# A change to a kernel

A Trainium2 kernel in raw Bass. Each change is traced through the code before it is run; then its result is given, and at the end why.

## The inputs

The reference program's inputs, by name, type and shape:

~~~text
L0_attn_x: float32 [8, 256, 128]
L0_attn_Wq: float32 [128, 128]
L0_attn_Wk: float32 [128, 128]
L0_attn_Wv: float32 [128, 128]
L0_attn_Wo: float32 [128, 128]
L0_attn_lq1: float32 [8]
L0_attn_lk1: float32 [8]
L0_attn_lq2: float32 [8]
L0_attn_lk2: float32 [8]
L0_ffn_Wr: float32 [128, 8]
L0_ffn_br: float32 [8]
L0_ffn_W1: float32 [8, 128, 512]
L0_ffn_b1: float32 [8, 512]
L0_ffn_g1: float32 [8, 512]
L0_ffn_be1: float32 [8, 512]
L0_ffn_W2: float32 [8, 512, 128]
L0_ffn_b2: float32 [8, 128]
L0_ffn_g2: float32 [8, 128]
L0_ffn_be2: float32 [8, 128]
~~~

## The kernel

This version passes the check below. Parts that the changes do not touch are left out, as marked.

~~~python
from contextlib import ExitStack
import math
import concourse.bass as bass
from concourse import mybir
F32 = mybir.dt.float32
BF16 = mybir.dt.bfloat16
I32 = mybir.dt.int32
U32 = mybir.dt.uint32
ALU = mybir.AluOpType
ACT = mybir.ActivationFunctionType
X = mybir.AxisListType.X
P = 128
BATCH, SEQ, DIM = 8, 256, 128
TOK = BATCH * SEQ
TT = TOK // P
NE, TOPK, FF = 8, 2, 512
FC = FF // P
SLOT_TILES = TOPK * TOK // P + NE - 1
PAIRS = (SLOT_TILES + 1) // 2
# ... lines 20 to 31 left out
LATE = PAIRS - 2
# ... lines 33 to 35 left out
AHEAD = 6
TABLES = (0, 2 * AHEAD, SLOT_TILES)
# ... lines 38 to 40 left out
class Steps:
    def __init__(self, eng, sem, n=0):
        self.eng, self.sem, self.n = eng, sem, n
    def __call__(self, ins):
        self.begin(ins)
        self.settle()
    def begin(self, ins):
        ins.then_inc(self.sem, 1)
        self.n += 1
    def settle(self):
        self.eng.wait_ge(self.sem, self.n)
class LoopSteps:
# ... lines 53 to 56 left out
    def __call__(self, ins):
        self.begin(ins)
        self.settle()
    def begin(self, ins):
        ins.then_inc(self.sem, 1)
        self.n += 1
    def settle(self):
        self.eng.wait_ge(self.sem, self.base + self.n)
class RunSteps(LoopSteps):
    def start(self, base, n=0):
        pass
def build(nc, x, Wq, Wk, Wv, Wo, lq1, lk1, lq2, lk2, Wr, br, W1, b1, g1, be1, W2, b2, g2, be2, out, stages=("f1", "at", "f2")):
    with ExitStack() as ctx:
# ... lines 70 to 73 left out
        banks = ctx.enter_context(nc.psum_tensor("bank", [P, 8, 512], F32))
        bank = [banks[:, i, :] for i in range(8)]
# ... lines 76 to 113 left out
        before = sb("before", [P, P], BF16)
# ... lines 115 to 173 left out
        hT = sb("hT", [P, 2, 2, FF])
        st1 = sb("st1", [P, 2, 2, 6])
        mv1 = sb("mv1", [P, 2, 2, 2])
        sd1 = sb("sd1", [P, 2, 2])
        r1 = sb("r1", [P, 2, 2])
        yy = sb("yy", [P, 2, 2, DIM])
# ... lines 180 to 227 left out
        cmat = hT[:, 0, 1, 0:P]
        qk = hT[:, 0, 0, :].rearrange("p (a u d) -> p a u d", a=2, u=2)
        part = hT[:, 1].bitcast(BF16).rearrange("p j f -> p (j f)")[:, 0:3 * 4 * DIM].rearrange("p (j w e) -> p j w e", j=3, w=2)
# ... lines 231 to 259 left out
        names = {"f1": "xnst oh slotp", "f2": "base pos sc"}
        common = ("mv sd xn xnTp xnTc lgp top gexp picked rankp slot eid "
                  "xg0 xg1 xg2 xg3 xTp xTc h relu bn mv1 sq1 hTp hTc A ya mv2 sq2 yz yf yst0 yst1 "
                  "dest yld0 yld1 pcomb comb lstep gsum gTp gTc be2 be2a")
        sems = {k: {n: sem(f"{k}_{n}") for n in f"{names[k]} {common}".split()} for k in stages if k != "at"}
# ... lines 265 to 271 left out
        def first_row(t, k):
            u = TOPK * t + k
            return sems["f1"][f"xg{u}"], 16 * len(range(u, SLOT_TILES, 4)) + 16
        def loads(b):
            ring = (sems["f2"]["yld0"], sems["f2"]["yld1"], sems["f1"]["dest"], s_ld_w2)
            return ring[b % 4], 16 * (b // 4 + 1) + (16 if b % 4 == 3 else 0)
        def moe_sync(sp, S, first):
# ... lines 279 to 281 left out
            if first:
                for p in range(PAIRS):
# ... lines 284 to 287 left out
                    if p % 2 == 1 and p // 2 <= NE:
                        empty_rows(sp, sems["f2"], p // 2)
# ... lines 290 to 294 left out
            sp.wait_ge(S["yst0"], 16 * PAIRS)
            sp.wait_ge(S["yst1"], 16 * (SLOT_TILES - PAIRS))
# ... lines 297 to 319 left out
        def scattered(q):
            semaphore, rows_before = (first_row(0, 0), (sems["f2"]["sc"], 0))[q]
# ... lines 322 to 324 left out
        def empty_rows(sp, S, e):
# ... lines 326 to 329 left out
            sp.dma_start(xr_dram[e * TOK:e * TOK + n * P, :].rearrange("(p c) w -> p (c w)", p=P), row_buf[1][:, 0:n * ROW]
                         ).then_inc(sems["f1"]["xnst"], 16)
        def second_copies(sp, S, d):
            sp.wait_ge(S["xn"], 2 * d + 2)
            sp.wait_ge(sems["f1"]["xnst"], EMPTIED + 16 * d)
            r = rows_of[d // 4][:, 2 * (d % 4):2 * (d % 4) + 2, :, 0:DIM]
            sp.dma_start(r[:, :, 1, :], r[:, :, 0, :]).then_inc(sems["f1"]["xnst"], 16)
# ... lines 337 to 343 left out
        def scatter_ready(pool, S, t):
            pool.wait_ge(S["pos"], 2 * (t // 2) + 2)
            pool.wait_ge(S["xn"], t + 1)
            if t == 0:
                pool.wait_ge(sems["f1"]["xnst"], EMPTIED)
            if t == HALF:
                pool.wait_ge(S["base"], 6)
        def scatter_copy(pool, t, k):
            if k and t < 12:
                pool.wait_ge(sems["f1"]["xnst"], EMPTIED + 16 * (t // 2 + 1))
# ... lines 354 to 357 left out
        def moe_gpsimd(pool, S, first):
            if not first:
                tiles = [range(min(2, SLOT_TILES - 2 * p)) for p in range(PAIRS)]
# ... lines 361 to 386 left out
                for p in range(2, PAIRS):
                    outgoing(p)
                    if p + 4 < PAIRS:
# ... lines 390 to 400 left out
            tiles = [range(min(2, SLOT_TILES - 2 * p)) for p in range(PAIRS)]
# ... lines 402 to 407 left out
            F = sems["f2"]
# ... lines 409 to 414 left out
            for p in range(PAIRS - 4):
# ... lines 416 to 436 left out
        def bias_rows(pool):
            st = Steps(pool, s_mask, NMASK)
            left, parts = lg[:, 0, :], picked
            st(pool.tensor_copy(parts[:, 0, :], brb[:]))
            st(pool.tensor_tensor(left, brb[:], parts[:, 0, :], ALU.subtract))
            st(pool.tensor_copy(parts[:, 1, :], left))
            st(pool.tensor_tensor(left, left, parts[:, 1, :], ALU.subtract))
            st(pool.tensor_copy(parts[:, 2, :], left))
# ... lines 445 to 490 left out
        def batch_best(dve, S, step, d):
            dve.wait_ge(S["lgp"], d + 1)
            o = routing_banks(d)[1]
            for j in range(2):
                step.begin(dve.max(best8[:, 2 * d + j, :], o[:, j * NE:(j + 1) * NE]))
        def batch_places(dve, S, step, d):
            o = routing_banks(d)[1]
            step.settle()
            for j in range(2):
                step.begin(dve.max_index(place8[:, 2 * d + j, :], best8[:, 2 * d + j, :], o[:, j * NE:(j + 1) * NE]))
        def batch_marks(dve, S, step, d):
            step.settle()
# ... lines 503 to 515 left out
            elif d < BATCH - 1:
                step(total)
            else:
                total.then_inc(S["base"], 1)
        def batch_slots(dve, S, step, d):
            dve.wait_ge(S["rankp"], d + 1)
            t2 = slice(2 * d, 2 * d + 2)
            if d in COUNTED:
                step.begin(dve.tensor_scalar(ntile_i[0:1], count_bank(COUNTED.index(d))[0:1], float(P - 1) if d == BATCH - 1 else 0.0, None, ALU.add))
            dve.tensor_tensor(gmix[:, :, t2, :], oh[:, :, t2, :],
                              routing_banks(d)[2].rearrange("p (a e) -> p a e", a=2)[:, None].to_broadcast([P, TOPK, 2, NE]),
                              ALU.mult).then_inc(S["pos"], 1)
            dve.wait_ge(S["pos"], 2 * d + 1)
            with nc.allow_low_precision(reason="one whole number and zeros"):
                dve.tensor_reduce(slot2[:].rearrange("p (k t) -> p k t", k=TOPK)[:, :, t2], gmix[:, :, t2, :], X, ALU.add).then_inc(S["pos"], 1)
        def turned_slot(g):
            return xnT[:, g % 3] if g % 3 < 2 else xg
        def turn_bank(g):
            return bank[(0, 1, 3, 4)[g]]
        def logit_bank(h):
            return bank[(2, 5)[h]]
        def own_rows(act, h):
            act.wait_ge(s_wmix, h + 1)
            for a in range(4):
                e = 4 * h + a
                last = act.activation(wmix[0:16, e * DIM:(e + 1) * DIM], bank[6 + h][0:16, a * DIM:(a + 1) * DIM], ACT.Copy,
                                      scale=mask16[:, e:e + 1])
            last.then_inc(s_mixed, 1)
        def own_bias(act, a, b):
            for t in range(a, b):
                last = act.activation(be2x[:, t, :], be2p[:], ACT.Copy, scale=own_t[:, t:t + 1])
            last.then_inc(s_be2x, 1)
        def deviations(act, S, g, n=2):
            a, b = n * g, n * g + n
            act.wait_ge(S["mv"], b)
# ... lines 551 to 556 stand in the diff
                act.wait_ge(S["xTp"], m + 1)
                if not (isinstance(m, int) and m < 2):
                    act.wait_ge(S["h"], m - 1)
                act.activation(xT[:, u, 0:k, :], x_at[:, 0:k * P].rearrange("p (j e) -> p j e", j=k), ACT.Copy, bias=1.0).then_inc(S["xTc"], 1)
            def relu(m, u, k=2):
                act.wait_ge(S["h"], m + 1)
                if not (isinstance(m, int) and m < 2):
                    act.wait_ge(S["hTp"], m - 1)
                    act.wait_ge(S["bn"], m - 1)
                act.activation(hh[:, u, 0:k, :], banks[:, h_at[u]:h_at[u] + k, :], ACT.Relu).then_inc(S["relu"], 1)
            def copy_hT(n, u, k=2):
                act.wait_ge(S["hTp"], n + 1)
                if not (isinstance(n, int) and n < 2):
                    act.wait_ge(S["A"], n - 1)
                act.copy(hT[:, u, 0:k, :], banks[:, 5:5 + k, :]).then_inc(S["hTc"], 1)
            def sqrt1(m, u, k=2):
                act.wait_ge(S["mv1"], m + 1)
                act.activation(sd1[:, u, 0:k], mv1[:, u, 0:k, 1], ACT.Sqrt, bias=eps_c[:]).then_inc(S["sq1"], 1)
            def sqrt2(m, u, k=2):
                act.wait_ge(S["mv2"], m + 1)
                act.activation(sd2[:, u, 0:k], mv2[:, u, 0:k, 1], ACT.Sqrt, bias=eps_c[:]).then_inc(S["sq2"], 1)
            def finish(m, u, k=2):
                act.wait_ge(S["yz"], m + 1)
                if not (isinstance(m, int) and m < 2):
                    act.wait_ge(S[f"yst{u}"], (m - u) * (8 if first else 16))
                for j in range(k):
                    last = act.activation(yo[:, u, j, :], yz[:, u, j, :], ACT.Copy, scale=r2[:, u, j:j + 1])
                last.then_inc(S["yf"], 1)
            return copy_xT, relu, copy_hT, sqrt1, sqrt2, finish
        def moe_scalar(act, S, first):
            if first:
                act.activation(spad, eps_c[:], ACT.Sqrt)
            if first:
                deviations(act, S, 0, 4)
                for g in range(1, 4):
                    deviations(act, S, g, 4)
                    turned_rows(act, S, g - 1, first)
                    if g == 1:
                        act.wait_ge(s_cols, 1)
                        act.copy(cols[:], bank[6][:, 0:96]).then_inc(s_colc, 1)
                        act.wait_ge(s_cols, 2)
                        act.copy(be2p[:], bank[7][:, 0:DIM]).then_inc(s_colc, 1)
                turned_rows(act, S, 3, first)
                hidden_weights_back(act, range(0, 3))
                act.wait_ge(s_ld_w2, 16)
                w2g = w2c[:].rearrange("p (a d) -> p a d", d=DIM)
                w2v = w2s[:].rearrange("p a c d -> p (a c) d")
                def scaled(h):
                    for a in range(16 * h, 16 * h + 16):
                        last = act.activation(w2g[:, a, :], w2v[:, a, :], ACT.Copy, scale=cols[:, a:a + 1])
                    last.then_inc(s_w2g, 1)
                scaled(0)
                hidden_weights_back(act, range(3, 6))
                scaled(1)
                act.wait_ge(S["top"], 1)
                act.activation(gden[:], mw[:], ACT.Exp).then_inc(S["gexp"], 1)
                act.wait_ge(A["lam"], 1)
                act.activation(lam_e[:], lam_s[:], ACT.Exp).then_inc(A["lame"], 1)
                act.activation(spad, eps_c[:], ACT.Sqrt)
                act.wait_ge(s_const, NCONST)
                own_rows(act, 0)
                hidden_weights_back(act, range(6, 8))
            def gates_turned():
                act.wait_ge(S["gTp"], 1)
                act.copy(gsT[:], gates_bank(first)).then_inc(S["gTc"], 1)
# ... lines 622 to 638 stand in the diff
                def own_b2(h):
                    act.wait_ge(s_b2m, h + 1)
                    act.copy(b2p[:, 512 * h:512 * h + 512], bank[6 + h][:]).then_inc(s_mixed, 1)
                own_b2(0)
                relu(0, 0)
# ... lines 644 to 652 stand in the diff
                    body(i * 2 + u, u)
            left = [min(2, max(0, SLOT_TILES - 2 * p)) for p in range(PAIRS + 2)]
            for n in range(PAIRS - 4, PAIRS):
                body(n, n % 2, kx=left[n + 2], kh=left[n + 1], k=left[n])
                if n >= LATE and first:
# ... lines 658 to 663 stand in the diff
                gates_turned()
                gate_diagonals(act, (4, 5, 12, 13))
        def turn_rows(pe, S, g, first):
            pe.wait_ge(S["xn"], 4 * g + 4)
            for j in range(4):
                last = pe.transpose(turn_bank(g)[:, j * P:(j + 1) * P], xn[:, 4 * g + j, :], ident[:])
            last.then_inc(S["xnTp"], 1)
        def logits(pe, S, g, first):
            pe.wait_ge(S["xnTc"], g + 1)
            for j in range(4):
                t = 4 * g + j
                last = pe.matmul(logit_bank(g // 2)[:, t * NE:(t + 1) * NE], turned_slot(g)[:, j, :], wrs[:], start=True, stop=True)
            last.then_inc(S["lgp"], 1)
        def tensor_pair(pe, S):
            x_at, h_at = pair_banks(S)
            def turn_x(m, i, u, k=2):
                if not (isinstance(m, int) and m == 0):
                    pe.wait_ge(S["xTc"], m)
                for j in range(k):
                    pe.wait_ge(S[f"xg{2 * u + j}"], i * 16 + 16)
                    last = pe.transpose(x_at[:, j * P:j * P + P], xg[:, 2 * u + j, :], ident[:])
                last.then_inc(S["xTp"], 1)
            def hidden(m, u, es):
                pe.wait_ge(S["xTc"], m + 1)
                if h_at[0] == h_at[1]:
                    if not (isinstance(m, int) and m == 0):
                        pe.wait_ge(S["relu"], m)
                elif not (isinstance(m, int) and m < 2):
                    pe.wait_ge(S["relu"], m - 1)
                for j, e in enumerate(es):
                    last = pe.matmul(bank[h_at[u] + j][:], xT[:, u, j, :], w1s[:, bass.ds(e * FF, FF)], start=True, stop=True)
                last.then_inc(S["h"], 1)
            def turn_h(n, u, k=2):
                pe.wait_ge(S["relu"], n + 1)
                if not (isinstance(n, int) and n == 0):
                    pe.wait_ge(S["hTc"], n)
                for j in range(k):
                    for c in range(FC):
                        last = pe.transpose(bank[5 + j][:, c * P:c * P + P], hh[:, u, j, c * P:(c + 1) * P], ident[:])
# ... lines 703 to 713 stand in the diff
        def moe_tensor(pe, S, first):
            def keep_warm(n, bk):
                for _ in range(n):
                    pe.matmul(bank[bk][:], ones16[:], iota_rep[:, 0:64, :].rearrange("p a b -> p (a b)"), start=True, stop=True)
            if first:
                turn_rows(pe, S, 0, first)
                pe.wait_ge(s_ld_w, 16 * 7)
                pe.wait_ge(s_const, N_REP)
                pe.transpose(bank[6][:, 0:96], rows, ident[0:96, 0:96]).then_inc(s_cols, 1)
                pe.matmul(bank[7][:, 0:DIM], rep8[:], be2r[:], start=True, stop=True).then_inc(s_cols, 1)
                pe.wait_ge(s_const, N_ROWS)
                keep_warm(5, 5)
                for g in range(1, 4):
                    turn_rows(pe, S, g, first)
                    logits(pe, S, g - 1, first)
                    if g < 3:
                        keep_warm(3, 5)
                logits(pe, S, 3, first)
                hidden_weights(pe, range(0, 3))
                pe.wait_ge(s_const, NCONST)
                pe.wait_ge(S["picked"], 1)
                pe.matmul(bank[3][:, 0:NE], before[:], picked[:, 0, :], start=True, stop=True)
                pe.matmul(bank[3][:, NE:TT * NE], before[:], picked[:, 1:TT, :], start=True, stop=False)
                for t in range(TT - 2, -1, -1):
                    w = TT - 1 - t
                    pe.matmul(bank[3][:, (t + 1) * NE:TT * NE].rearrange("p (a b) -> p a b", b=NE), ones16[:],
                              picked[:, t:t + 1, :].to_broadcast([P, w, NE]), start=False, stop=(t == 0),
                              skip_group_check=(t > 0))
                for t in range(TT):
                    last = pe.matmul(bank[4][:, 0:NE], ones16[:], picked[:, t, :], start=(t == 0), stop=(t == TT - 1))
                last.then_inc(S["rankp"], 1)
                hidden_weights(pe, range(3, 6))
                weight_sums(pe, 0, range(FC))
# ... lines 747 to 762 left out
            def body(n, i, u, e, kx=2, kh=2, k=2):
                turn_h(n, u, k)
                if kx:
                    turn_x(n + 2, i + 1, u, kx)
                if kh:
                    hidden(n + 1, 1 - u, e[2:2 + kh])
                if first and isinstance(n, int) and n >= LATE:
                    late_turned(n - LATE)
                second(n, u, e[0:k])
            def late_turned(t):
                pe.wait_ge(S["oh"], 5 + t)
                pe.wait_ge(S["relu"], PAIRS - 1)
# ... lines 775 to 785 left out
            if first:
# ... lines 787 to 802 left out
                body(1, 0, 1, e[2:])
            with pe.Fori(1 if first else AHEAD // 2, PAIRS // 2 - 2) as i:
                e = experts(pe, eid, i * 4, 6)
                for u in range(2):
                    body(i * 2 + u, i, u, e[2 * u:])
            left = [min(2, max(0, SLOT_TILES - 2 * p)) for p in range(PAIRS + 2)]
            e = experts(pe, eid, 2 * PAIRS - 8, 7)
            pe.wait_ge(s_be2x, 3)
            for n in range(PAIRS - 4, PAIRS):
                if n == PAIRS - 1 and first:
                    pe.wait_ge(S["gTc"], 1)
                    shared_bias(0)
                body(n, n // 2, n % 2, e[2 * (n - PAIRS + 4):], kx=left[n + 2], kh=left[n + 1], k=left[n])
# ... lines 816 to 832 left out
        def late_products(pe, p):
            S = sems["f1"]
            pe.wait_ge(S["yf"], p + 1)
            pe.wait_ge(S["xnTc"], 6)
            for j in range(min(2, SLOT_TILES - 2 * p)):
                for t in range(2):
                    last = pe.matmul(bank[BE2_BANKS[0]][:, t * DIM:(t + 1) * DIM], late_oT[:, t, 2 * (p - LATE) + j, :], yo[:, p % 2, j, :],
                                     start=False, stop=(p == PAIRS - 1), skip_group_check=True)
            if p == PAIRS - 1:
                last.then_inc(S["be2"], 1)
        def row_stats(dve, S, a, b):
            for t in range(a, b):
                dve.bn_stats(stats[:, t, :], xs[:, t, :]).then_inc(sems["f1"]["lstep"], 1)
            for t in range(a, b):
                dve.wait_ge(sems["f1"]["lstep"], (0 if S is sems["f1"] else TT + 4 * PAIRS) + t + 1)
                dve.bn_aggr(mv[:, t, :], stats[:, t, :]).then_inc(S["mv"], 1)
        def row_norm(dve, S, step, a, b, n):
            dve.wait_ge(S["sd"], n)
            step(dve.reciprocal(rstd[:, a:b], sdev[:, a:b]))
# ... lines 852 to 876 left out
        def tile_table(dve, S, step, q):
# ... lines 878 to 882 left out
            else:
                step.settle()
            step(dve.tensor_scalar(one(ntile_i), one(ntile_i), 7, None, ALU.arith_shift_right))
            step(dve.tensor_tensor(one(ntile), one(ntile_i), used[:, 0:NE], ALU.subtract))
            step.begin(dve.tensor_tensor(stride[:], stride[:], one(ntile), ALU.subtract))
# ... lines 888 to 892 left out
            step.begin(dve.tensor_reduce(eidf[:, a:b], ecmp[:, 0:n], X, ALU.add))
# ... lines 894 to 902 left out
        def tiles_used(dve, S, step, q):
# ... lines 904 to 909 left out
            step.begin(dve.tensor_tensor(stride[:], used[:, 1:NE + 1], used[:, 0:NE], ALU.subtract))
# ... lines 911 to 914 left out
        def gate_pairs(dve, S, step):
            dve.wait_ge(S["gexp"], 1)
            step(dve.tensor_scalar(m12[:, 0, :], gden[:], 2.0, 2.0, ALU.mult, ALU.add))
            step(dve.reciprocal(gate[:, 0, :], m12[:, 0, :]))
# ... lines 919 to 924 left out
        def late_norm(dve, S, step, d):
            a, b = 2 * d, 2 * d + 2
            dve.wait_ge(S["sd"], 2 * (BATCH - 2) + d - 5)
            step(dve.reciprocal(rstd[:, a:b], sdev[:, a:b]))
# ... lines 929 to 975 left out
                w4 = [P, 40, 2, 8]
                oh4 = oh_hi[:, :, :, c].rearrange("p s e (a b) -> p s e a b", b=8)
                step(dve.tensor_tensor(oh_lo[:, :, c].rearrange("p e (a b) -> p e a b", b=8), lo4[:, None].to_broadcast(v4),
                                       iota_rep[:, :, None, :].to_broadcast(v4), ALU.is_equal))
                step(dve.tensor_tensor(oh4[:, 1], hi4[:, None].to_broadcast(w4), iota_rep[:, 0:40, None, :].to_broadcast(w4), ALU.is_equal))
                step(dve.tensor_tensor(oh4[:, 0], oh4[:, 1], tc4[:, None].to_broadcast(w4), ALU.mult))
                dve.tensor_scalar(oh_hi[:, 1, :, c], oh_hi[:, 1, :, c], row_id[:], None, ALU.mult).then_inc(S["oh"], 1)
            step(dve.tensor_tensor(end[:], start[:], ntile[:], ALU.add))
            step(dve.tensor_tensor(ecmp[:], tile_iota[0:1, :, None].to_broadcast([1, 48, NE]),
                                   end[0:1, None, :].to_broadcast([1, 48, NE]), ALU.is_ge))
            step(dve.tensor_reduce(eidf[:], ecmp[:], X, ALU.add))
            dve.wait_ge(s_ld_a, 80)
            step(dve.tensor_tensor(lam_p[:], lam_in[:, 0:4:2, :], lam_in[:, 1:4:2, :], ALU.mult))
            dve.tensor_reduce(lam_s[:], lam_p[:], X, ALU.add).then_inc(A["lam"], 1)
            dve.wait_ge(S["slotp"], 1)
            step(dve.tensor_copy(slot_t[:], bank[5][:, 0:40]))
            step(dve.scalar_tensor_tensor(slot_f[:], bank[5][:, 40:80], float(YBASE), slot_t[:], ALU.mult, ALU.add))
            step(dve.tensor_scalar(slot_i[:], slot_f[:], float(TOPK * TOK - YBASE), None, ALU.add))
            dve.tensor_scalar(slot_u[:], slot_i[:], TOPK * TOK - 1, 1, ALU.bitwise_and, ALU.logical_shift_right).then_inc(S["slot"], 1)
            pack_experts(dve, S, step, 0, 40)
        def vector_pair(dve, S, steps):
            ls = steps(dve, S["lstep"])
            PER, BEFORE = 4, TT if S is sems["f1"] else 0
            def stats1(m, u, k=2):
                dve.wait_ge(S["relu"], m + 1)
                if not (isinstance(m, int) and m < 2):
                    dve.wait_ge(S["sq1"], m - 1)
                for j in range(k):
                    last = dve.bn_stats(st1[:, u, j, :], hh[:, u, j, :])
                last.then_inc(S["bn"], 1)
            def moments1(m, u, k=2):
                dve.wait_ge(S["bn"], m + 1)
                dve.memset(hold[:, 0:1], 0.0)
# ... lines 1009 to 1022 stand in the diff
                dve.wait_ge(S["ya"], m + 1)
                ls(dve.tensor_scalar(yy[:, u, 0:k, :], yy[:, u, 0:k, :], 0.0, None, ALU.max))
                for j in range(k):
                    last = dve.bn_stats(st2[:, u, j, :], yy[:, u, j, :])
                ls(last)
                dve.memset(hold[:, 1:2], 0.0)
                for j in range(k):
                    last = dve.bn_aggr(mv2[:, u, j, :], st2[:, u, j, :])
                last.then_inc(S["mv2"], 1)
            def y_norm(m, u, es):
                k = len(es)
                ls.start(m * PER + BEFORE, 3)
                dve.wait_ge(S["sq2"], m + 1)
                if not (isinstance(m, int) and m < 2):
                    dve.wait_ge(S["yf"], m - 1)
                ls.begin(dve.reciprocal(r2[:, u, 0:k], sd2[:, u, 0:k]))
                for j, e in enumerate(es):
# ... lines 1040 to 1058 stand in the diff
                e = experts(dve, eid, 0, 2)
                body(0, 0)
                body(1, 1, e)
            with dve.Fori(1 if first else AHEAD // 2, PAIRS // 2 - 2) as i:
                e = experts(dve, eid, i * 4 - 2, 4)
                for u in range(2):
                    body(i * 2 + u, u, e[2 * u:2 * u + 2])
            e = experts(dve, eid, 2 * PAIRS - 10, 8)
            for n in range(PAIRS - 4, PAIRS):
                body(n, n % 2, e[2 * (n - PAIRS + 4):2 * (n - PAIRS + 4) + 2], k=left[n], kh=left[n + 1])
# ... lines 1069 to 1075 stand in the diff
            for q in (1, 2, 3, 0) if first else (0, 2):
                dve.wait_ge(S["be2"], 5 if first and q == 0 else q + 1)
                x4 = xs[:, 4 * q:4 * q + 4, :]
                dve.tensor_tensor(x4, x4, bank[BE2_BANKS[q]][:].rearrange("p (t d) -> p t d", t=4), ALU.add).then_inc(S["be2a"], 1)
            if not first:
                gate_diagonals(dve, (6, 7, 14, 15))
        PE_BATCHES = (2, 3, 6, 7)
        COMBINED = (4, 8, 13, 13, 12, 17, 18, 18)
        LOAD_ORDER, STORE_ORDER = (0, 2, 1, 3, 4, 6, 5, 7), (0, 1, 4, 2, 3, 5, 6, 7)
        def diag_at(t):
            return t // 8 * 4 + t % 4
        def gates_bank(first):
            return bank[5 if first else 1][:, 0:P]
        def gate_diagonals(eng, tiles):
            eng.wait_ge(sems["f2"]["gsum"], 1)
            for t in tiles:
                for k in range(TOPK):
                    g = gate[:, k, t:t + 1]
                    if eng is nc.scalar:
                        last = eng.activation(diag8[:, diag_at(t), k, :], ident[:], ACT.Copy, scale=g)
                    else:
                        last = eng.tensor_scalar(diag8[:, diag_at(t), k, :], ident[:], g, None, ALU.mult)
            last.then_inc(s_diag, 1)
        def combine_tensor(pe, S):
            pe.wait_ge(s_diag, 2)
            for b in PE_BATCHES:
                pe.wait_ge(*loads(b))
                for t in (2 * b, 2 * b + 1):
                    for k in range(TOPK):
                        last = pe.matmul(bank[BE2_BANKS[t // 4]][:, (t % 4) * DIM:(t % 4 + 1) * DIM], diag8[:, diag_at(t), k, :], yk_last[:, t, k, :],
                                         start=False, stop=(k == TOPK - 1), skip_group_check=True)
                last.then_inc(S["pcomb"], 1)
        def combine_vector(dve, S):
            def weigh_rows(b, done):
# ... lines 1110 to 1131 left out
        def stages_of(t):
            return [not isinstance(t, int) or 0 <= t - k < BATCH for k in range(4)]
        def att_gpsimd(pool, S):
# ... lines 1135 to 1178 left out
            F = sems["f2"]
# ... lines 1180 to 1194 left out
            for t in range(BATCH + 3):
# ... lines 1196 to 1199 left out
                if t == 0:
                    pool.wait_ge(S["yst0"], 8 * PAIRS)
                    pool.wait_ge(S["yst1"], 8 * PAIRS)
# ... lines 1203 to 1217 left out
                for g, r, k in SCATTERED[0].get(t, ()):
                    if k == 0:
                        scatter_ready(pool, F, r)
                    if g is not None:
# ... lines 1222 to 1240 left out
                for g, r, k in SCATTERED[1].get(t, ()):
                    if k == 0:
                        scatter_ready(pool, F, r)
                    if g is not None:
# ... lines 1245 to 1249 left out
        def att_scalar(act):
# ... lines 1251 to 1255 left out
            F = sems["f2"]
            copy_xT, relu, copy_hT, sqrt1, sqrt2, finish = scalar_pair(act, F, False)
# ... lines 1258 to 1266 left out
            def turn(t, par):
# ... lines 1268 to 1273 left out
                def expo(g):
                    act.wait_ge(A["st"], c * 8 + g + 1)
                    if not (isinstance(c, int) and c == 0):
# ... lines 1277 to 1343 left out
            relu(0, 0)
# ... lines 1345 to 1348 left out
            act.activation(orr[:], oms[:], ACT.Sqrt).then_inc(A["rms"], 1)
            copy_xT(2, 0)
            relu(1, 1)
            sqrt1(0, 0)
            outputs_turned(d, bank[1])
            copy_hT(1, 1)
            copy_xT(3, 1)
            sqrt2(0, 0)
            relu(2, 0)
            deviations(act, F, d)
            finish(0, 0)
            sqrt1(1, 1)
            turned_batch(act, F, d)
            copy_hT(2, 0)
            sqrt2(1, 1)
            relu(3, 1)
            copy_xT(4, 0)
            sqrt1(2, 0)
            finish(1, 1)
            copy_hT(3, 1)
            sqrt2(2, 0)
            copy_xT(5, 1)
            relu(4, 0)
            finish(2, 0)
            sqrt1(3, 1)
            relu(5, 1)
            copy_hT(4, 0)
            sqrt2(3, 1)
            copy_xT(6, 0)
            finish(3, 1)
            sqrt1(4, 0)
            copy_hT(5, 1)
            relu(6, 0)
# ... lines 1382 to 1388 stand in the diff
            st(pool.tensor_scalar(first, row_id[:], 65.0, 64.0, ALU.is_ge, ALU.mult))
            st(pool.tensor_tensor(jcol, row_id[:], first, ALU.subtract))
            st(pool.tensor_scalar(jcol, jcol, 1.0, None, ALU.subtract))
            st(pool.tensor_scalar(first, jcol, 0.0, None, ALU.is_equal))
            st(pool.tensor_scalar(jback, first, 256.0, None, ALU.mult))
            st(pool.tensor_tensor(jback, jback, jcol, ALU.add))
            io, io64 = lo_iota[:], lo_iota[:, 0:64]
            st(pool.tensor_scalar(mlhs[:, 0, :], io, jcol, None, ALU.is_equal))
            st(pool.tensor_scalar(mrhs[:, 0, :], io64, jcol, -BIG, ALU.is_gt, ALU.mult))
            st(pool.tensor_scalar(mlhs[:, 1, :], io, 63.0, None, ALU.subtract))
            st(pool.tensor_scalar(mlhs[:, 1, :], mlhs[:, 1, :], jcol, None, ALU.is_equal))
            st(pool.tensor_scalar(mlhs[:, 1, 0:64], mlhs[:, 1, 0:64], first, None, ALU.max))
            st(pool.tensor_scalar(mrhs[:, 1, :], io64, jcol, -BIG, ALU.is_ge, ALU.mult))
            st(pool.tensor_scalar(mlhs[:, 2, :], io, jback, None, ALU.is_equal))
            st(pool.tensor_scalar(mlhs[:, 2, 64:P], mlhs[:, 2, 64:P], first, None, ALU.max))
            st(pool.tensor_scalar(mrhs[:, 2, :], io64, jback, -BIG, ALU.is_lt, ALU.mult))
            st(pool.tensor_scalar(mlhs[:, 3, :], io, 64.0, None, ALU.subtract))
            st(pool.tensor_scalar(mlhs[:, 3, :], mlhs[:, 3, :], jcol, None, ALU.is_equal))
            st(pool.tensor_scalar(mrhs[:, 3, :], io64, jcol, -BIG, ALU.is_lt, ALU.mult))
        def att_tensor(pe):
            def keep_warm(n, bk=3):
                for _ in range(n):
                    pe.matmul(bank[bk][:], ones16[:], iota_rep[:, 0:64, :].rearrange("p a b -> p (a b)"), start=True, stop=True)
            F = sems["f2"]
            pe.wait_ge(sems["f1"]["ya"], PAIRS)
            pe.wait_ge(s_mask, NMASK)
            pe.wait_ge(s_ld_a, 80)
            for j in range(4):
                last = pe.transpose(bank[5][:, j * P:(j + 1) * P], wrow[:, j, :], ident[:])
            last.then_inc(A["wT"], 1)
            late_products(pe, PAIRS - 1)
            keep_warm(20)
            pe.wait_ge(A["wTc"], 1)
# ... lines 1422 to 1620 left out
        def att_vector(dve, step):
            a_step, b_step, d_step = (LoopSteps(dve, A[n]) for n in ("astep", "bstep", "dstep"))
            def early_combine(b):
                S = sems["f1"]
# ... lines 1625 to 1636 left out
            F = sems["f2"]
            dve.wait_ge(sems["f1"]["be2a"], 4)
# ... lines 1639 to 1666 left out
            def pieces(a):
                if not (isinstance(a, int) and a == 0):
# ... lines 1669 to 1678 left out
            def row_max(b, n):
                u, h0, per = (0, 8 * n, 4) if n < 2 else (1, 4 * (n - 2), 2)
                low = 0 if isinstance(b, int) and b == 0 and n % 2 else 2
# ... lines 1682 to 1686 left out
            def max_parts(b):
                if not (isinstance(b, int) and b == 0):
# ... lines 1689 to 1697 left out
            def weigh(d):
                dve.wait_ge(A["ot"], d + 1)
                obs = banks[:, 0:2, :].rearrange("p u (r e) -> p u r e", e=32)
                d_step(dve.reciprocal(rsum[:], obs[:, :, :, VD]))
# ... lines 1702 to 1715 left out
            def rms(d):
                dve.wait_ge(A["rms"], d + 1)
                if isinstance(d, int) and d == BATCH - 1:
                    d_step(dve.reciprocal(orr[:], orr[:]))
# ... lines 1720 to 1724 left out
            def turn(t, par):
# ... lines 1726 to 1730 left out
                if A_:
                    dve.wait_ge(sems["f1"]["comb"], t + 1)
# ... lines 1733 to 1750 left out
                if routed is not None:
# ... lines 1752 to 1754 left out
                if routed is not None:
                    batch_places(dve, F, step, routed)
                if t == BATCH + 1:
                    batch_marks(dve, F, step, routed)
                if D_:
                    rms(d)
                if t == BATCH + 1:
                    table_experts(dve, F, step, 0)
                    tiles_used(dve, F, step, 0)
                if A_:
                    split(t, 0)
                if B_:
                    row_max(b, 3)
                if A_:
                    split(t, 1)
                if B_:
                    row_max(b, 4)
                if routed is not None and t != BATCH + 1:
                    batch_marks(dve, F, step, routed)
                if A_:
                    pieces(t)
                if t == 0:
                    early_combine(1)
                if routed is not None:
                    batch_slots(dve, F, step, routed)
                if D_:
                    residual(d)
                if B_:
                    row_max(b, 5)
                    max_parts(b)
                if A_:
                    assert a_step.n == A_STEPS, a_step.n
                if B_:
                    assert b_step.n == B_STEPS, b_step.n
# ... lines 1789 to 1795 stand in the diff
            dve.wait_ge(A["x2"], d)
            row_stats(dve, F, 2 * d - 2, 2 * d)
            late_norm(dve, F, step, d - 1)
            weigh(d)
            outputs(d)
            stats1(0, 0)
            mean_squares(d)
            moments1(0, 0)
            batch_best(dve, F, step, d - 1)
            batch_places(dve, F, step, d - 1)
# ... lines 1806 to 1811 stand in the diff
            dve.wait_ge(A["x2"], BATCH)
            row_stats(dve, F, 2 * d, TT)
            y_norm(0, 0, e[0:2])
# ... lines 1815 to 1820 stand in the diff
            batch_best(dve, F, step, d)
            batch_places(dve, F, step, d)
# ... lines 1823 to 1828 stand in the diff
            stats1(3, 1)
# ... lines 1830 to 1835 stand in the diff
            table_experts(dve, F, step, 1)
# ... lines 1837 to 1842 stand in the diff
            stats1(6, 0)
            y_norm(4, 0, e[8:10])
        def bias_parts(pool, st):
            pool.wait_ge(s_dve, 1)
            pool.wait_ge(s_ld_w, 16 * 7)
            st(pool.tensor_copy(b1hi[:, 0, :], b1s))
            st(pool.tensor_tensor(b1lo[:], b1s, b1hi[:, 0, :], ALU.subtract))
            st(pool.tensor_copy(b1hi[:, 1, :], b1lo[:]))
            st(pool.tensor_tensor(b1lo[:], b1lo[:], b1hi[:, 1, :], ALU.subtract))
            st(pool.tensor_copy(b1hi[:, 2, :], b1lo[:]))
            for j in range(3):
                pool.dma_start(b1p[j:j + 1, :], b1hi[:, j, :]).then_inc(s_b1d, 16)
        def hidden_weights(pe, experts_):
            pe.wait_ge(s_const, N_CENTER)
            pe.wait_ge(s_ld_w1, 16)
            pe.wait_ge(s_b1d, 48)
            for e in experts_:
                if e >= 3:
                    pe.wait_ge(s_colc, 2 + e - 2)
                b = bank[W1_BANKS[e % 3]]
                pe.matmul(b[:], cmat, w1s[:, e * FF:(e + 1) * FF], start=True, stop=False)
                pe.matmul(b[:], ones16[:], b1p[:, e * FF:(e + 1) * FF], start=False, stop=True).then_inc(s_cols, 1)
        def hidden_weights_back(act, experts_):
            for e in experts_:
                act.wait_ge(s_cols, 2 + e + 1)
                act.activation(w1s[:, e * FF:(e + 1) * FF], bank[W1_BANKS[e % 3]][:], ACT.Copy, scale=1.0 / P).then_inc(s_colc, 1)
        W1_BANKS = (0, 1, 7)
        def center_weights(dve, step):
            dve.wait_ge(s_bc, 16)
            w2cv = w2c[:].rearrange("p (a c d) -> p a c d", a=NE, c=FC)
            for h in range(2):
                dve.wait_ge(s_wmix, 3 + h)
                dve.wait_ge(s_w2g, h + 1)
# ... lines 1876 to 1892 left out
        def _(sp):
# ... lines 1894 to 1906 left out
            for k in sems:
                moe_sync(sp, sems[k], k == list(sems)[0])
            sp.wait_ge(s_out, 16 * BATCH)
        @block.gpsimd
        def _(pool):
# ... lines 1912 to 1955 left out
            pool.wait_ge(sems["f1"]["xn"], TT)
# ... lines 1957 to 1973 left out
            moe_gpsimd(pool, sems["f1"], True)
            att_gpsimd(pool, sems["f1"])
            moe_gpsimd(pool, sems["f2"], False)
        @block.scalar
        def _(act):
            act.wait_ge(s_const, N_EPS)
            for k in stages:
                att_scalar(act) if k == "at" else moe_scalar(act, sems[k], k == stages[0])
        @block.tensor
        def _(pe):
# ... lines 1984 to 1986 left out
            for n, k in enumerate(stages):
                att_tensor(pe) if k == "at" else moe_tensor(pe, sems[k], n == 0)
        @block.vector
        def _(dve):
            step = Steps(dve, s_dve)
            step(dve.memset(row_buf[1][:, 0:NE * FF // 2], 0.0))
            moe_vector(dve, sems["f1"], step, True)
            att_vector(dve, step)
            moe_vector(dve, sems["f2"], step, False)
            combine_vector(dve, sems["f2"])
# ... lines 1997 to 1999 left out
STAGES = ("f1", "at", "f2")
# ... lines 2001 to 2015 left out
~~~

## The check

Each version is built for the chip and then run in the instruction-level simulator with its race detector on. The run must end, and the outputs must be finite and agree with the reference within bounds. A version can fail by a data race, a semaphore race, a deadlock, NaN or inf, wrong values, a read of memory that it has not written, or a refusal by the build. The simulator fills memory that was never written with NaN and refuses most reads of bytes that still belong to an earlier tile. The race detector takes semaphore waits and drains, with what follows from them, as order. Queue order serves between TensorE's matmuls and transposes, except in the row-tile case below; on another engine it does not order a compute instruction's write after an earlier compute instruction's read, whatever the distance. It also counts as data races, when nothing orders them, two engines on one PSUM bank and 32-partition quadrant, reads included; two matmuls from different row tiles of one tiling mode into one bank and quadrant; and two Pool instructions in which different Q7 cores both read or both write the same 16 partitions, the cores being counted from each operand's start partition. A wait on an engine's compute instruction covers its earlier compute instructions. Most reads of SBUF or PSUM bytes last written under another tensor's name are refused, padding included.

## Change 1, to the kernel above

~~~diff
--- before.py
+++ after.py
@@ -551,6 +551,8 @@
             act.activation(sdev[:, a:b], mv[:, a:b, 1], ACT.Sqrt, bias=eps_c[:]).then_inc(S["sd"], 1)
         def pair_banks(S):
             return (bank[0], (1, 3)) if S is sems["f1"] else (bank[2], (3, 3))
+        def y_bank(u, j):
+            return bank[7][:, (2 * u + j) * DIM:(2 * u + j + 1) * DIM]
         def scalar_pair(act, S, first):
             x_at, h_at = pair_banks(S)
             def copy_xT(m, u, k=2):
@@ -622,17 +624,17 @@
             if first:
                 gates_turned()
             copy_xT, relu, copy_hT, sqrt1, sqrt2, finish = scalar_pair(act, S, first)
-            def body(n, u, kx=2, kh=2, k=2, lag=True):
+            def body(n, u, kx=2, kh=2, k=2, lag=2):
                 copy_hT(n, u, k)
+                if lag > 1:
+                    finish(n - 2, u)
                 if kx:
                     copy_xT(n + 2, u, kx)
+                if kh:
+                    relu(n + 1, 1 - u, kh)
                 sqrt1(n, u, k)
                 if lag:
                     sqrt2(n - 1, 1 - u)
-                if kh:
-                    relu(n + 1, 1 - u, kh)
-                if lag:
-                    finish(n - 1, 1 - u)
             if first:
                 copy_xT(0, 0)
                 own_rows(act, 1)
@@ -644,9 +646,9 @@
                 own_b2(1)
                 copy_xT(1, 1)
                 own_bias(act, 0, 4)
-                body(0, 0, lag=False)
+                body(0, 0, lag=0)
                 own_bias(act, 4, 10)
-                body(1, 1)
+                body(1, 1, lag=1)
                 own_bias(act, 10, 16)
             with act.Fori(1 if first else AHEAD // 2, PAIRS // 2 - 2) as i:
                 for u in range(2):
@@ -658,6 +660,7 @@
                     act.wait_ge(S["xnTp"], n - LATE + 5)
                     act.copy(late_oT[:, n - LATE].rearrange("p n e -> p (n e)"), bank[LATE_BANKS[n - LATE]][:, 0:LATE_TILES * P]
                              ).then_inc(S["xnTc"], 1)
+            finish(PAIRS - 2, (PAIRS - 2) % 2, left[PAIRS - 2])
             sqrt2(PAIRS - 1, (PAIRS - 1) % 2, left[PAIRS - 1])
             finish(PAIRS - 1, (PAIRS - 1) % 2, left[PAIRS - 1])
             if not first:
@@ -703,11 +706,11 @@
                 last.then_inc(S["hTp"], 1)
             def second(n, u, es):
                 pe.wait_ge(S["hTc"], n + 1)
-                if not (isinstance(n, int) and n < 1):
-                    pe.wait_ge(S["ya"], n)
+                if not (isinstance(n, int) and n < 2):
+                    pe.wait_ge(S["ya"], n - 1)
                 for j, e in enumerate(es):
                     for c in range(FC):
-                        last = pe.matmul(bank[7][:, j * DIM:(j + 1) * DIM], hT[:, u, j, c * P:(c + 1) * P],
+                        last = pe.matmul(y_bank(u, j), hT[:, u, j, c * P:(c + 1) * P],
                                          w2c[:, bass.ds(e * (FC * DIM) + c * DIM, DIM)], start=(c == 0), stop=(c == FC - 1))
                 last.then_inc(S["A"], 1)
             return turn_x, hidden, turn_h, second
@@ -1009,14 +1012,15 @@
                 for j in range(k):
                     last = dve.bn_aggr(mv1[:, u, j, :], st1[:, u, j, :])
                 last.then_inc(S["mv1"], 1)
-            def y_sums(m, u, es):
-                k = len(es)
+            def y_scale(m, u, k=2):
                 ls.start(m * PER + BEFORE)
                 dve.wait_ge(S["sq1"], m + 1)
-                ls(dve.reciprocal(r1[:, u, 0:k], sd1[:, u, 0:k]))
+                ls.begin(dve.reciprocal(r1[:, u, 0:k], sd1[:, u, 0:k]))
+            def y_sums(m, u, es):
+                ls.settle()
                 dve.wait_ge(S["A"], m + 1)
                 for j, e in enumerate(es):
-                    last = dve.scalar_tensor_tensor(yy[:, u, j, :], bank[7][:, j * DIM:(j + 1) * DIM], r1[:, u, j:j + 1],
+                    last = dve.scalar_tensor_tensor(yy[:, u, j, :], y_bank(u, j), r1[:, u, j:j + 1],
                                                     b2p[:, bass.ds(e * DIM, DIM)], ALU.mult, ALU.add)
                 last.then_inc(S["ya"], 1)
             def y_stats(m, u, k):
@@ -1040,19 +1044,20 @@
                     last = dve.scalar_tensor_tensor(yz[:, u, j, :], yy[:, u, j, :], mv2[:, u, j, 0:1], g2b[:, bass.ds(e * DIM, DIM)],
                                                     ALU.subtract, ALU.mult)
                 last.then_inc(S["yz"], 1)
-            def y_part(m, u, es):
-                y_sums(m, u, es)
-                y_stats(m, u, len(es))
-            return stats1, moments1, y_sums, y_stats, y_part, y_norm
+            return stats1, moments1, y_scale, y_sums, y_stats, y_norm
         def expert_loop_vector(dve, S, step, first):
-            stats1, moments1, y_sums, y_stats, y_part, y_norm = vector_pair(dve, S, LoopSteps)
+            stats1, moments1, y_scale, y_sums, y_stats, y_norm = vector_pair(dve, S, LoopSteps)
             def body(n, u, es=None, k=2, kh=2):
+                if es is not None:
+                    y_scale(n - 1, 1 - u, len(es))
                 moments1(n, u, k)
                 if es is not None:
-                    y_part(n - 1, 1 - u, es)
-                    y_norm(n - 1, 1 - u, es)
+                    y_sums(n - 1, 1 - u, es)
+                    y_stats(n - 1, 1 - u, len(es))
                 if kh:
                     stats1(n + 1, 1 - u, kh)
+                if es is not None:
+                    y_norm(n - 1, 1 - u, es)
             left = [min(2, max(0, SLOT_TILES - 2 * p)) for p in range(PAIRS + 2)]
             if first:
                 stats1(0, 0)
@@ -1069,7 +1074,9 @@
                 if n == PAIRS - 3 and not first:
                     gate_pairs(dve, S, step)
             e = experts(dve, eid, SLOT_TILES - 1, 1)
-            y_part(PAIRS - 1, (PAIRS - 1) % 2, e)
+            y_scale(PAIRS - 1, (PAIRS - 1) % 2, 1)
+            y_sums(PAIRS - 1, (PAIRS - 1) % 2, e)
+            y_stats(PAIRS - 1, (PAIRS - 1) % 2, 1)
             y_norm(PAIRS - 1, (PAIRS - 1) % 2, e)
             if not first:
                 gate_sums(dve, S, step)
@@ -1382,7 +1389,6 @@
             sqrt1(5, 1)
             copy_xT(7, 1)
             sqrt2(4, 0)
-            finish(4, 0)
         def mask_factors(pool):
             st = Steps(pool, s_mask)
             jcol, first, jback = mrow[:, 0:1], mrow[:, 1:2], mrow[:, 2:3]
@@ -1789,7 +1795,7 @@
                 if D_:
                     assert d_step.n == D_STEPS, d_step.n
             turns(dve, turn)
-            stats1, moments1, y_sums, y_stats, y_part, y_norm = vector_pair(dve, F, RunSteps)
+            stats1, moments1, y_scale, y_sums, y_stats, y_norm = vector_pair(dve, F, RunSteps)
             d = BATCH - 1
             e = experts(dve, eid, 0, 4) + experts(dve, eid, 4, 8)
             d_step.start(d * D_STEPS)
@@ -1806,6 +1812,7 @@
             rms(d)
             batch_marks(dve, F, step, d - 1)
             stats1(1, 1)
+            y_scale(0, 0)
             y_sums(0, 0, e[0:2])
             residual(d, bank[1])
             y_stats(0, 0, 2)
@@ -1815,6 +1822,7 @@
             batch_slots(dve, F, step, d - 1)
             moments1(1, 1)
             late_norm(dve, F, step, d)
+            y_scale(1, 1)
             y_sums(1, 1, e[2:4])
             stats1(2, 0)
             y_stats(1, 1, 2)
@@ -1823,6 +1831,7 @@
             moments1(2, 0)
             y_norm(1, 1, e[2:4])
             batch_marks(dve, F, step, d)
+            y_scale(2, 0)
             y_sums(2, 0, e[4:6])
             batch_slots(dve, F, step, d)
             y_stats(2, 0, 2)
@@ -1830,6 +1839,7 @@
             y_norm(2, 0, e[4:6])
             moments1(3, 1)
             tile_table(dve, F, step, 1)
+            y_scale(3, 1)
             y_sums(3, 1, e[6:8])
             stats1(4, 0)
             y_stats(3, 1, 2)
@@ -1837,6 +1847,7 @@
             y_norm(3, 1, e[6:8])
             moments1(4, 0)
             stats1(5, 1)
+            y_scale(4, 0)
             y_sums(4, 0, e[8:10])
             moments1(5, 1)
             y_stats(4, 0, 2)
~~~

### Trace

1. The hunks in order.
- `y_bank(u, j)`: new view, bank 7, columns `(2u+j)*128` to `+128`.
- Scalar `body`: `finish(n-2, u)` now follows `copy_hT`, and `relu` moves ahead of `sqrt1`. Touches `yz`, `yo`, `r2`, `hh`, and the semaphores `h`, `hTp`, `bn`, `relu`, `yz`, `yf`, `yst{u}`.
- Scalar prologue: `lag=0` and `lag=1`.
- Scalar epilogue: `finish(PAIRS-2)` added.
- `second`: the wait becomes `ya >= n-1` for n ≥ 2, and the output goes to `y_bank(u, j)`.
- Vector: `y_scale` (reciprocal into `r1`, with `ls.begin`) is split from `y_sums` (`ls.settle`, read of `y_bank`).
- Vector `body` is reordered, `y_part` is removed, and the epilogue is expanded.
- `att_scalar`: `finish(4, 0)` removed.
- `att_vector`: five `y_scale` calls added.

2. Constants and bounds. `SLOT_TILES` = 2·2048/128 + 7 = 39, `PAIRS` = 20, `LATE` = 18, `AHEAD // 2` = 3. `y_bank` covers columns 0–255 for u=0 and 256–511 for u=1. The largest view, `y_bank(1, 1)`, ends at column 512, which is the bank's edge. Each matmul writes 128 fp32 columns inside one bank, so the operands are legal. Both parities are in bank 7 on all 128 partitions, so they share all four quadrants.

3. What orders the TensorE writes to bank 7 against the VectorE reads?
- Writer: `second(n)` runs the matmuls and then `last.then_inc(S["A"], 1)`, giving A = n+1.
- Reader: `y_sums(m)` runs `dve.wait_ge(S["A"], m + 1)`, reads `y_bank(u, j)`, and then `last.then_inc(S["ya"], 1)`, giving ya = m+1.
- Old code: `second(n)` waited `ya >= n`, so `y_sums(n-1)` had finished. Writes and reads alternated strictly.
- New code: `second(1)` has no `ya` wait, because the guard is `n < 2`. `second(n)` for n ≥ 2 waits `ya >= n-1`, which covers only `y_sums(n-2)`.
- Byte reuse is safe: `second(n)` overwrites the columns that `y_sums(n-2)` read (same u), and `ya >= n-1` covers that read.
- The open pair is `second(n)` against `y_sums(n-1)`.

4. Does another wait place `y_sums(0)` before `second(1)` in f1? The waits ahead of `second(1)` are followed back to VectorE.
- `second(1)`: `hTc >= 2`, from ScalarE `copy_hT(1, 1)`, which waits `hTp >= 2` and has no `A` wait for n < 2.
- `turn_h(1)`: `relu >= 2`, `hTc >= 1`. `turn_x(3)`: `xTc >= 3` and an `xg` load. `hidden(2)`: `xTc >= 3`, `relu >= 1`.
- ScalarE waits on VectorE that precede `copy_hT(1)` in this pipeline: `sqrt1(0)` waits `mv1 >= 1`, which is `moments1(0)`. `relu(1)` has no `bn` wait because m < 2.
- VectorE order: `stats1(0)`, then `body(0)` = `moments1(0)`, `stats1(1)`, then `body(1)` = `y_scale(0)`, `moments1(1)`, `y_sums(0)`.
- The latest VectorE point of the pipeline that ScalarE has seen is `moments1(0)`, which is earlier than `y_sums(0)`.
- The lines that release the `xg` loads (GpSimd, lines 402–407) and part of the TensorE prologue (lines 787–802) are left out. The printed waits give no such order.

5. Does `second(1)` come before `y_sums(0)` instead? The VectorE waits up to that read are `sq1 >= 1` (`sqrt1(0)`), `bn >= 2` (VectorE's own), the `lstep` settle, and `A >= 1` (`second(0)` only). `sqrt1(0)` sits in scalar `body(0)`, after `relu(1)`, which waited `h >= 2`. That is `hidden(1)`, issued before `second(0)`. VectorE therefore knows nothing of TensorE beyond `second(0)`. TensorE's write of columns 256–511 and VectorE's read of columns 0–255 are unordered in both directions.

6. The same test on a middle trip, n = 8.
- `second(8)` waits `hTc >= 9` and `ya >= 7` (`y_sums(6)`).
- `copy_hT(8)` follows scalar `body(7)`. That body holds `finish(5)` (`yz >= 6`), `relu(8)` (`bn >= 7`, `stats1(6)`), `sqrt1(7)` (`mv1 >= 8`) and `sqrt2(6)` (`mv2 >= 7`).
- `moments1(7)` and `y_stats(6)` lie in vector `body(7)`. `y_sums(7)` lies in vector `body(8)`.
- `hidden(9)` waits `xTc >= 10`, from `copy_xT(9)` in scalar `body(7)`. In f2 it also waits `relu >= 9`, again from `body(7)`.
- `turn_x(10)` waits `xTc >= 10`, the same point.
- None of these reaches `y_sums(7)`. The last pair behaves alike: `second(19)` waits `ya >= 18` while `y_sums(18)` raises ya to 19.
- The Trainium skill, "PSUM — Partial Sum Buffer", states that two engines on one bank and quadrant collide even at disjoint columns. The check counts this as a data race. It recurs on each trip from n = 1.

7. Written-bits. `start=(c == 0)` clears the bits of the whole bank but not its data, per the same page. TensorE matmuls run in program order, and each group of 4 ends before the next `start`. No open group loses its bits, and the unread half keeps its values.

8. Do the `finish` counts still add up?
- f1: bodies 0 and 1 skip it, bodies 2–19 give `finish(0..17)`, and the epilogue gives 18 and 19. The total is 20.
- f2: `att_scalar` gives 0–3, and `body(6)`, the first loop trip with i = 3, gives `finish(4, 0)`. This replaces the removed call with the same parity.
- In bodies the default k=2 is right, since `left[17]` = 2. `left[18]` = 2 and `left[19]` = 1 are passed explicitly.

9. Is there a cycle on `yf`? `y_norm(m)` waits `yf >= m-1`, which is `finish(m-2)` in scalar `body(m)`. That call needs `yz >= m-1` (vector `body(m-1)`) and `copy_hT(m)`, which needs `A >= m-1` and so `ya >= m-3`. All of these precede `y_norm(m)` in vector `body(m+1)`. Next, `sqrt2(n-1)` needs `y_stats(n-1)` in vector `body(n)`, which needs `sq1 >= n` from scalar `body(n-1)` and `A >= n`. `stats1(n+1)` needs `relu(n+1)`, which is now issued earlier. At the f2 seam `y_norm(5)` needs `yf >= 4`, and `finish(3, 1)` remains in `att_scalar`. The printed waits form no cycle. The store lines that wait on `yf` are left out.

10. The `lstep` numbering. `y_scale` starts at `m*4 + BEFORE` and begins step 1, `y_sums` settles on base+1, `y_stats` takes steps 2 and 3, and `y_norm` restarts at 3 and takes step 4. `moments1` and `stats1` fall between them and do not touch `ls`, so the count stays at 4 per pair. The `r1` read is closed by `ls.settle()`.

11. SBUF reuse.
- `r1[:, u]` and `yy[:, u]` rewritten for pair m: `sq1 >= m+1` comes from `sqrt1(m)`, issued after `finish(m-2)`, which waited `yz >= m-1`. That wait covers the VectorE reads of pair m-2.
- `sd1[:, u]` rewritten by `sqrt1(m)`: it waits `mv1 >= m+1`. `moments1(m)` follows `y_scale(m-2)`, and a wait on its compute instruction covers VectorE's earlier compute instructions.
- `sd2[:, u]` rewritten by `sqrt2(m)`: `mv2 >= m+1` follows `y_norm(m-2)`.
- `yz` and `r2`: `yf >= m-1` holds as before.

12. Weighing. Steps 2 and 7–11 close on printed lines. Steps 4–6 leave TensorE's `second(n)` and VectorE's `y_sums(n-1)` on bank 7, all quadrants, with no semaphore path either way. The detector judges by waits rather than by timing, so the gap is present on each schedule. It is first met in f1 at `second(1)` against `y_sums(0)`, ahead of any comparison of values. The forecast is a data race by PSUM bank conflict.

Verdict before the run: it fails with a data race (chance of passing: 3 in 100).

### Result

The version failed with a data race.

~~~text
PsumBankConflict: PSUM bank conflict (core 0): PE WRITE(bank) and the earlier DVE READ(bank) both use PSUM bank 7, partitions 0-31, and nothing orders them: the earlier instruction is DVE instruction #143 and engine PE is only synchronized with DVE instructions through #135.
Prior Instruction I-7425 : DVE TensorScalarPtr out=[dt.float32@yy_set+128:[[512, 128], [1, 128]]] in=[dt.float32@bank_set+3712:[[4096, 128], [1, 128]], dt.float32@r1_set+1:[[4, 128], [1, 1]], dt.float32@b2p_set:R[DVE_tmp_7434][[1024, 128], [1, 128]]] op0=AluOpType.mult reverse0=False op1=AluOpType.add reverse1=False apply_transpose=False is_tensor_scalar_addr=False is_scalar_tensor_tensor=True is_tensor_tensor_scan=False negate_second_output=False  update:S[f1_ya]++1
Current Instruction I-3138 :  PE Matmult out=[dt.float32@bank_set+3840:[[4096, 128], [1, 128]]] in=[dt.float32@w2c_set:R[PE_tmp_3136][[4096, 128], [1, 128]], dt.float32@hT_set+1024:[[2048, 128], [1, 128]]] start_tensor_calc=True stop_tensor_calc=False tile_size=(128, 128) tile_position=(0, 0) 
~~~

## Trying a fix

Steps 3 to 6 found it: DVE #143 is `y_sums(0)`, PE writes `y_bank(1, 0)` at 3840 in `second(1)`, and PE knows DVE only through #135. The relaxed `ya` guard set it off. Bank 7 needs strict alternation again; f1 already uses the other seven.

~~~diff
--- before.py
+++ after.py
@@ -707,6 +707,6 @@
             def second(n, u, es):
                 pe.wait_ge(S["hTc"], n + 1)
-                if not (isinstance(n, int) and n < 2):
-                    pe.wait_ge(S["ya"], n - 1)
+                if not (isinstance(n, int) and n < 1):
+                    pe.wait_ge(S["ya"], n)
                 for j, e in enumerate(es):
                     for c in range(FC):
~~~

`second(n)` now waits for `y_sums(n-1)`, while `A` still holds that read behind `second(n-1)`, so bank 7 alternates in both stages. `y_sums(n-1)` needs only TensorE and ScalarE `body(n-1)`, so the restored wait closes no printed cycle. The split reciprocal, reordered bodies, later `finish` and column halves stay. The remaining risk is a fault the first one hid: a store line left out, or attention using the upper columns of bank 7. A pass is likely. Chance of passing: 82 in 100.

The patched version passed the check.

The run confirms that the restored `ya` wait and guard clear the conflict in the simulator; the patched version was not run on a chip. The patch cures the fault with no more order than one shared bank needs. It gives up the overlap of `second(n)` with `y_sums(n-1)`, which leaves the column halves of `y_bank` without a use. The other hunks passed together, and none was tested alone.

## Why change 1 failed

The rule comes from the check and from the Trainium skill, "PSUM — Partial Sum Buffer": two engines collide per bank and quadrant, whatever the columns. The original kernel kept these accesses apart with `pe.wait_ge(S["ya"], n)`; the loosened wait guarded byte reuse only.

By that page, a chip is harmed wherever the two overlap in time: status 1004 and mostly wrong reads (not run).

The trace in hindsight. Steps 3 to 5 decided it, and they hold. Step 3 isolated the open pair, and steps 4 and 5 found no wait in either direction. Step 12 overstates: it counts step 9 as closed on printed lines, although the store lines are left out.

Step 4 rested on left-out lines: the release of the `xg` loads and part of the TensorE prologue. The message settles that doubt, since TensorE's last known VectorE instruction, eight before the read, fits step 4's `moments1(0)`. Step 5 placed `hidden(1)` before `second(0)` without the printed prologue. Its list of VectorE waits omits `relu >= 2` in `stats1(1)`; that wait reaches TensorE no further than `hidden(1)`, so the conclusion stands.

Step 9 left the stores that wait on `yf` open. The patched version differs only in the `ya` wait and its guard, which add order, and it ran to the end in the simulator, so the stores close no cycle there. The recurrence on later trips in step 6 was not shown by a run, which stopped at the first conflict. The trace named no second fault, and the passing run showed none.

To carry over. When a change double-buffers a matmul output and loosens the wait by one trip, check that the two buffers lie in different PSUM banks or quadrants. Accesses of two engines to one bank and quadrant, reads included, need a wait between them even at disjoint columns.
